# A change to a kernel

A Trainium2 kernel in raw Bass. Each change is traced through the code before it is run; then its result is given, and at the end why.

## The inputs

The reference program's inputs, by name, type and shape:

~~~text
x: float32 [16, 256, 256]
ctx_1024: float32 [16, 120, 256]
mask_Bx1xSxS2_ik1: int32 [16, 1, 256, 120]
L0_attn_pos_emb: float32 [2048, 256]
L0_attn_global_memory: float32 [1, 64, 256]
L0_attn_conv_w: float32 [256, 256, 4]
L0_attn_conv_b: float32 [256]
L0_attn_gate_w: float32 [512, 256]
L0_attn_gate_b: float32 [256]
L0_attn_out_w: float32 [256, 256]
L0_attn_out_b: float32 [256]
L0_xattn_Wq: float32 [256, 256]
L0_xattn_Wk: float32 [256, 256]
L0_xattn_Wv: float32 [256, 256]
L0_xattn_Wo: float32 [256, 256]
L0_ffn_router_w: float32 [8, 256]
L0_ffn_w1: float32 [8, 512, 256]
L0_ffn_w2: float32 [8, 256, 512]
L0_ffn_w3: float32 [8, 512, 256]
~~~

## The kernel

This version passes the check below. Parts that the changes do not touch are left out, as marked.

~~~python
from contextlib import ExitStack
import numpy as np
import concourse.bass as bass
from concourse import mybir
F32 = mybir.dt.float32
BF16 = mybir.dt.bfloat16
I32 = mybir.dt.int32
U32 = mybir.dt.uint32
ALU = mybir.AluOpType
ACT = mybir.ActivationFunctionType
AX_X = mybir.AxisListType.X
P = 128
D = 256
DT = D // P
H = 16
HD = D // H
HU = H // DT
NB = 16
S = 256
NT = S // P
TILES = NB * NT
G = 64
CK = 4
KX = 120
E = 8
HID = 512
HT = HID // P
TOKENS = NB * S
TOP = 2
N_ST = (TOP * TOKENS + E * (P - 1)) // P
SPARE = TOKENS + 1
GROUP = 16
EPS = 1e-5
SCALE = 1.0 / float(np.sqrt(HD))
Q_PARTS = (0, 0, 0, 1, 1, 2)
K_PARTS = (0, 1, 2, 0, 1, 0)
SLOTS = len(Q_PARTS)
KS = SLOTS * HD
class Memory:
    def __init__(self, nc, a, ctx):
        self.nc, self.a, self.ctx = nc, a, ctx
        self.xres = self.sb("xres", [P, TILES, D])
        self.ident = self.sb("ident", [P, P])
        self.neg_ident = self.sb("neg_ident", [P, P], BF16)
        self.eps = self.sb("eps", [P, 4])
        self.scores = [self.ps(f"ps_scores{i}", [P, HU, P]) for i in range(2)]
        self.turn = self.ps("ps_turn", [P, HU, P])
        self.half = [self.turn[:, 4 * g:4 * g + 4, :] for g in range(2)]
        self.out = self.ps("ps_out", [P, 4, P])
        self.misc = self.ps("ps_misc", [P, 512])
    def sb(self, name, shape, dt=F32, ctx=None):
        return (ctx or self.ctx).enter_context(self.nc.sbuf_tensor(name, shape, dt))
    def ps(self, name, shape):
        return self.ctx.enter_context(self.nc.psum_tensor(name, shape, F32))
    def sem(self, name):
        return self.ctx.enter_context(self.nc.semaphore(name))
def build(nc, a):
    with ExitStack() as ctx:
        m = Memory(nc, a, ctx)
        with ExitStack() as c:
            self_attention(m, c)
        m.w1s = m.sb("w1s", [P, E * DT, HID])
        m.w3s = m.sb("w3s", [P, E * DT, HID])
        m.w2s = m.sb("w2s", [P, E * HT, D])
        with ExitStack() as c:
            cross_attention(m, c)
        with ExitStack() as c:
            experts(m, c)
def self_attention(m, ctx):
# ... lines 70 to 72 left out
    UPR = 2 * DT * NT
    OPR = UPR // 2
    R = 2
    NP = NB // R
    GK = 3 * G
# ... lines 78 to 110 left out
    w_scr = [nc.dram_tensor(f"w_scr{i}", [3, D, R * S], BF16, kind="Internal").ap() for i in range(2)]
    g_scr = [nc.dram_tensor(f"g_scr{i}", [3, D, GK], BF16, kind="Internal").ap() for i in range(2)]
    x_first, first_in, const_in = sem("x_first"), sem("first_in"), sem("const_in")
    x_in = [sem("x_in0"), sem("x_in1")]
    pool_set, dve_set, bias_set = sem("pool_set"), sem("dve_set"), sem("bias_set")
    stats_done, mv_done, rstd_done, norm_done, w_done = (
        sem(n) for n in ("stats_done", "mv_done", "rstd_done", "norm_done", "w_done"))
    wT_made, wT_read, w_first, w_split = (sem(n) for n in ("wT_made", "wT_read", "w_first", "w_split"))
    row0_stored, row0_stacked, w_stored, w_stacked = (
        sem(n) for n in ("row0_stored", "row0_stacked", "w_stored", "w_stacked"))
    vl_done, xb_done, vg_done = sem("vl_done"), sem("xb_done"), sem("vg_done")
    mem_made, mem_read, conv_made, conv_read, gT_made, gT_read = (
# ... lines 123 to 130 left out
    N_FIRST, N_CONST = 2 * 16, 9 * 16
    side = [m.half[i].rearrange("p a b -> p (a b)") for i in range(2)]
    def unit(s):
        return s // 4, s // 2 % 2, s % 2
    def sync_program(sp):
        x_t = a["x"].rearrange("b (n p) d -> p (b n) d", p=P)
        def load_x(p):
            t = R * NT * p
            if p > 1:
                sp.wait_ge(x_in[p % 2], 16 * (p // 2))
            sp.dma_start(m.xres[:, t:t + R * NT, :], x_t[:, t:t + R * NT, :]).then_inc(x_in[p % 2], 16)
        def stack(dst, scratch, parts, loaded):
            for s, part in enumerate(parts):
                sp.dma_start(dst[s * HD:(s + 1) * HD], scratch[part].rearrange("(h d) t -> d h t", d=HD))\
                    .then_inc(loaded, 16)
        def stack_first_pair(r, stored, stacked):
            rows = w_scr[0][:, :, r * S:(r + 1) * S]
            sp.wait_ge(w_split, 3 * r + 3)
            sp.dma_start(rows.rearrange("c (k p) t -> p c k t", p=P), wp[:, :, :, r, :]).then_inc(stored, 16)
            sp.wait_ge(stored, 16)
            stack(qs[0][:, :, r, :], rows, Q_PARTS, stacked)
            stack(ks[0][:, :, r, :], rows, K_PARTS, stacked)
        def stack_w(p):
            i = p % 2
            sp.wait_ge(w_split, 3 * R * (p + 1))
            sp.wait_ge(w_stacked, 192 * p)
            sp.dma_start(w_scr[i].rearrange("c (k p) t -> p c k t", p=P), wp[:].rearrange("p c k r t -> p c k (r t)"))\
                .then_inc(w_stored, 16)
            sp.wait_ge(w_stored, 16 * p + 16)
            if p > 1:
                sp.wait_ge(scored, R * UPR * (p - 1))
            stack(qs[i][:].rearrange("k h r t -> k h (r t)"), w_scr[i], Q_PARTS, w_stacked)
            stack(ks[i][:].rearrange("k h r t -> k h (r t)"), w_scr[i], K_PARTS, w_stacked)
        def stack_g(p):
            i = p % 2
            sp.wait_ge(g_split, 3 * p + 3)
            if p > 0:
                sp.wait_ge(g_stacked, 96 * p)
            sp.dma_start(g_scr[i].rearrange("c (k p) t -> p c k t", p=P), gp[:]).then_inc(g_stored, 16)
            sp.wait_ge(g_stored, 16 * p + 16)
            if p > 1:
                sp.wait_ge(scored, R * UPR * (p - 1))
            stack(gs[i][:], g_scr[i], K_PARTS, g_stacked)
        sp.dma_start(m.xres[:, 0:NT, :], x_t[:, 0:NT, :]).then_inc(x_first, 16)
        sp.dma_start(m.ident[:], a["ident"]).then_inc(first_in, 16)
        sp.dma_start(pos[:], a["pos_emb"][0:S].rearrange("(n p) d -> p n d", p=P)).then_inc(first_in, 16)
        sp.dma_start(m.xres[:, NT:2 * NT, :], x_t[:, NT:2 * NT, :]).then_inc(x_in[0], 16)
        load_x(1)
        stack_first_pair(0, row0_stored, row0_stacked)
        stack_first_pair(1, w_stored, w_stacked)
        stack_g(0)
        for p in range(1, NP):
            if p < NP - 1:
                load_x(p + 1)
            stack_w(p)
            stack_g(p)
    def gpsimd_program(pool):
        def deviations(c):
            i = c % 2
            pool.wait_ge(mv_done, NT * c + NT)
            if c > 1:
                pool.wait_ge(norm_done, NT * (c - 1))
            pool.tensor_scalar(rstd[i][:], mv[i][:, :, 1:2], EPS, None, ALU.add).then_inc(rstd_done, 1)
            pool.wait_ge(rstd_done, 2 * c + 1)
            pool.tensor_tensor(rstd[i][:], rstd[i][:], m.eps[:, 0:1].unsqueeze(1).broadcast_to((P, NT, 1)),
                               ALU.pow).then_inc(rstd_done, 1)
        def add_pos(c):
            pool.wait_ge(norm_done, NT * c + NT)
            pool.tensor_tensor(w[c % 4][:], w[c % 4][:], pos[:], ALU.add).then_inc(w_done, 1)
        def add_out_bias(c):
            x = m.xres[:, NT * c:NT * c + NT, :]
            pool.wait_ge(norm_done, NT * c + NT)
            pool.tensor_tensor(x, x, out_b[:].unsqueeze(1).broadcast_to((P, NT, D)), ALU.add).then_inc(xb_done, 1)
        def split_w(c):
            r = c % R
            pool.wait_ge(w_first, c + 1)
            if c > 0:
                pool.wait_ge(w_split, 3 * c)
            pool.tensor_tensor(rest[:], wT[:, :, r, :], wp[:, 0, :, r, :], ALU.subtract).then_inc(w_split, 1)
            pool.wait_ge(w_split, 3 * c + 1)
            pool.tensor_copy(wp[:, 1, :, r, :], rest[:]).then_inc(w_split, 1)
            pool.wait_ge(w_split, 3 * c + 2)
            pool.tensor_tensor(wp[:, 2, :, r, :], rest[:], wp[:, 1, :, r, :], ALU.subtract).then_inc(w_split, 1)
        def values_of(c):
            i, g = c % 2, slice(0, G) if c % R == 0 else slice(G, P)
            pool.wait_ge(w_done, c + 1)
            if c > 1:
                pool.wait_ge(valued, UPR * (c - 1))
            pool.tensor_copy(vl[i][:, :, :, 0:HD], w[c % 4][:].rearrange("p n (h d) -> p n h d", d=HD))\
                .then_inc(vl_done, 1)
            pool.wait_ge(conv_read, c // R + 1)
            pool.wait_ge(vl_done, c + 1)
            pool.tensor_copy(vg[i][g, :, 0:HD], gn[g, :].rearrange("p (h d) -> p h d", d=HD)).then_inc(vg_done, 1)
            pool.wait_ge(vg_done, c + 1)
        def split_g(p):
            pool.wait_ge(g_first, p + 1)
            pool.tensor_tensor(grest[:], gT[:], gp[:, 0, :, :], ALU.subtract).then_inc(g_split, 1)
            pool.wait_ge(g_split, 3 * p + 1)
            pool.tensor_copy(gp[:, 1, :, :], grest[:]).then_inc(g_split, 1)
            pool.wait_ge(g_split, 3 * p + 2)
            pool.tensor_tensor(gp[:, 2, :, :], grest[:], gp[:, 1, :, :], ALU.subtract).then_inc(g_split, 1)
        def difference(b):
            pool.wait_ge(att_read, NT * b + NT)
            if b > 0:
                pool.wait_ge(half_done, b)
            pool.tensor_tensor(diffT[:], attT[:, 0:DT, :], attT[:, DT:2 * DT, :], ALU.subtract).then_inc(diff_done, 1)
        pool.memset(m.eps[:, 0:1], -0.5).then_inc(pool_set, 1)
        pool.wait_ge(pool_set, 1)
        deviations(0)
        for i in range(2):
            pool.memset(vl[i][:], 1.0).then_inc(pool_set, 1)
            pool.memset(vg[i][:], 1.0).then_inc(pool_set, 1)
        pool.wait_ge(first_in, N_FIRST)
        pool.wait_ge(pool_set, 5)
        add_pos(0)
        deviations(1)
        add_pos(1)
        split_w(0)
        pool.wait_ge(const_in, N_CONST)
        pool.tensor_scalar(gate_b[:], gate_b[:], 0.5, None, ALU.mult).then_inc(bias_set, 1)
        split_w(1)
        pool.wait_ge(w_split, 6)
        pool.tensor_copy(vg[0][G:P, :, 0:HD], memory[G:P, :].rearrange("p (h d) -> p h d", d=HD)).then_inc(pool_set, 1)
        pool.wait_ge(pool_set, 6)
        pool.tensor_copy(vg[1][0:G, :, 0:HD], memory[0:G, :].rearrange("p (h d) -> p h d", d=HD)).then_inc(pool_set, 1)
        pool.wait_ge(pool_set, 7)
        split_g(0)
        values_of(0)
        deviations(2)
        add_pos(2)
        for c in range(3):
            add_out_bias(c)
        for b in range(NB + 1):
            ahead, nxt, even = b + 3 < NB, b // R + 1 < NP, b % R == 0
            if ahead:
                deviations(b + 3)
                add_pos(b + 3)
            if b + 1 < NB:
# ... lines 269 to 279 left out
    def tensor_program(pe):
        def turn_w(c, bank):
            pe.wait_ge(w_done, c + 1)
            for k in range(DT):
                for n in range(NT):
                    mm = pe.transpose(bank[:, k * S + n * P:k * S + (n + 1) * P], w[c % 4][:, n, k * P:(k + 1) * P],
                                      m.ident[:])
            mm.then_inc(wT_made, 1)
        def compress(p):
            taps = [(k, t) for k in range(DT) for t in range(CK)]
            pe.wait_ge(wT_read, R * p + R)
            for n, (k, t) in enumerate(taps):
                mm = pe.matmul(m.misc[:, 0:D], wT[:, k, :, :].rearrange("p r (g t) -> p t (r g)", t=CK)[:, t, :],
                               conv_w[:, k, t, :], start=(n == 0), stop=(n == len(taps) - 1))
            mm.then_inc(conv_made, 1)
        def turn_g(p):
            pe.wait_ge(conv_read, p + 1)
            for k in range(DT):
                mm = pe.transpose(m.misc[:, k * P:(k + 1) * P], gn[:, k * P:(k + 1) * P], m.ident[:])
            mm.then_inc(gT_made, 1)
        def scores(b, s):
            n, kind, f = unit(s)
            p, r, U = b // R, b % R, UPR * b + s
            i = p % 2
            ps = m.scores[s % 2]
            keys = (lambda h: gs[i][:, f * HU + h, r * G:r * G + P]) if kind else \
                (lambda h: ks[i][:, f * HU + h, r, n * P:(n + 1) * P])
            queries = lambda h: qs[i][:, f * HU + h, r, n * P:(n + 1) * P]
            if s == 0 and b == 0:
                pe.wait_ge(row0_stacked, 192)
            elif s == 0:
                pe.wait_ge(w_stacked, 192 * p + 192)
            if s == 2:
                pe.wait_ge(g_stacked, 96 * p + 96)
            if U > 1:
                pe.wait_ge(exped, U - 1)
            for h in range(HU):
                mm = pe.matmul(ps[:, h, :], keys(h), queries(h), start=(h % 4 == 0), stop=False,
                               skip_group_check=True)
            if kind:
                pe.wait_ge(maxed, U)
                for h in range(HU):
                    mm = pe.matmul(m.turn[:, h, :], queries(h), keys(h), start=(h % 4 == 0), stop=(h % 4 == 3),
                                   skip_group_check=True)
            mm.then_inc(scored, 1)
        def subtract_max(b, s):
            pe.wait_ge(maxed, UPR * b + s + 1)
            for h in range(HU):
                mm = pe.matmul(m.scores[s % 2][:, h, :], rowmax[s % 2][:, h:h + 1].broadcast_to((P, P)),
                               m.neg_ident[:], start=False, stop=(h % 4 == 3), skip_group_check=True)
            mm.then_inc(shifted, 1)
        def values(b, s):
            n, kind, f = unit(s)
            i, U = b % 2, UPR * b + s
            if s == 0:
                pe.wait_ge(vl_done, b + 1)
                pe.wait_ge(vg_done, b + 1)
            if f == 0 and U > 0:
                pe.wait_ge(out_copied, U // 2)
            pe.wait_ge(exped, U + 1)
            for h in range(HU):
                v = vg[i][:, f * HU + h, :] if kind else vl[i][:, n, f * HU + h, :]
                j = h % 4
                mm = pe.matmul(m.out[32 * j:32 * j + 32, 2 * f + h // 4, :], v, probs[s % 2][:, h, :], start=True,
                               stop=True, tile_position=(0, 32 * j), skip_group_check=True)
            mm.then_inc(valued, 1)
        def turn_back(b, n, kind, bank):
            o = OPR * b + 2 * n + kind
            pe.wait_ge(out_copied, o + 1)
            for g in range(4):
                mm = pe.transpose(bank[:, g * P:(g + 1) * P], outT[kind][:, g, :], m.ident[:])
            mm.then_inc(back_made, 1)
        def turn_att(b, n, bank):
            pe.wait_ge(back_read, OPR * b + 2 * n + 2)
            for kind in range(2):
                for k in range(DT):
                    c = (kind * DT + k) * P
                    mm = pe.transpose(bank[:, c:c + P], att[n][kind][:, k * P:(k + 1) * P], m.ident[:])
            mm.then_inc(att_made, 1)
        def gate(b):
            pe.wait_ge(att_read, NT * b + NT)
            for o in range(DT):
                for c in range(2 * DT):
                    mm = pe.matmul(m.misc[:, o * S:(o + 1) * S], gate_w[:, c, o * P:(o + 1) * P], attT[:, c, :],
                                   start=(c == 0), stop=(c == 2 * DT - 1))
            mm.then_inc(gate_made, 1)
        def project(b):
            pe.wait_ge(mixed, b + 1)
            for n in range(NT):
                for k in range(DT):
                    mm = pe.matmul(m.misc[:, n * D:(n + 1) * D], mixT[:, k, n * P:(n + 1) * P], out_w[:, k, :],
                                   start=(k == 0), stop=(k == DT - 1))
            mm.then_inc(proj_made, 1)
        pe.wait_ge(first_in, N_FIRST)
        turn_w(0, m.misc)
        turn_w(1, side[1])
        pe.wait_ge(const_in, N_CONST)
        for k in range(DT):
            mm = pe.transpose(side[0][:, k * G:(k + 1) * G], memory[0:G, k * P:(k + 1) * P], m.ident[0:G, 0:G])
        mm.then_inc(mem_made, 1)
        compress(0)
        turn_g(0)
        pe.wait_ge(dve_set, 1)
        scores(0, 0)
        for b in range(NB + 1):
            p = b // R
            some, more, old, even, nxt = b < NB, b < NB - 1, b > 0, b % R == 0, b // R + 1 < NP
            if some:
                subtract_max(b, 0)
                scores(b, 1)
            if old:
                turn_back(b - 1, 1, 0, side[1])
                values(b - 1, UPR - 1)
            if some:
                subtract_max(b, 1)
                if old:
                    pe.wait_ge(att_read, NT * (b - 1) + 1)
                    pe.wait_ge(back_read, OPR * (b - 1) + 3)
                else:
                    pe.wait_ge(mem_read, 1)
                    pe.wait_ge(wT_read, 2)
                scores(b, 2)
            if nxt:
                if b > 1:
                    pe.wait_ge(proj_read, b - 1)
                if even:
                    if b == 0:
                        pe.wait_ge(gT_read, 1)
                    turn_w(b + 2, m.misc)
                else:
                    turn_g(p + 1)
            if some:
                values(b, 0)
            if some:
                subtract_max(b, 2)
                scores(b, 3)
            if old:
                if nxt and even:
                    pe.wait_ge(wT_read, b + 3)
                elif nxt:
                    pe.wait_ge(gT_read, p + 2)
                else:
                    pe.wait_ge(proj_read, b - 1)
                turn_back(b - 1, 1, 1, m.misc)
            if some:
                values(b, 1)
            if some:
                subtract_max(b, 3)
                scores(b, 4)
            if old:
                turn_att(b - 1, 1, m.misc)
            if nxt and even:
                turn_w(b + 3, side[1])
            if some:
                values(b, 2)
            if some:
                subtract_max(b, 4)
                scores(b, 5)
            if old:
                gate(b - 1)
            if some:
                turn_back(b, 0, 0, side[0])
                values(b, 3)
            if some:
                subtract_max(b, 5)
                pe.wait_ge(back_read, OPR * b + 1)
                if nxt and even:
                    pe.wait_ge(wT_read, b + 4)
                scores(b, 6)
            if nxt and even:
                if old:
                    pe.wait_ge(tanh_done, DT * b)
                compress(p + 1)
            if some:
                values(b, 4)
            if some:
                subtract_max(b, 6)
                scores(b, 7)
                if nxt and even:
                    pe.wait_ge(conv_read, p + 2)
                elif old:
                    pe.wait_ge(tanh_done, DT * b)
                turn_back(b, 0, 1, m.misc)
                values(b, 5)
            if some:
                subtract_max(b, 7)
            if more:
                scores(b + 1, 0)
            if old:
                if some:
                    pe.wait_ge(back_read, OPR * b + 2)
                project(b - 1)
            if some:
                turn_att(b, 0, side[0])
                values(b, 6)
    def scalar_program(act):
        def copy_wT(c, bank):
            act.wait_ge(wT_made, c + 1)
            if c > 1:
                act.wait_ge(w_split, 3 * (c - 2) + 1)
                act.wait_ge(conv_made, c // R)
            act.copy(wT[:, :, c % R, :], bank.rearrange("p (k t) -> p k t", k=DT)).then_inc(wT_read, 1)
        def first_w(c):
            p = c // R
            act.wait_ge(wT_read, c + 1)
            if p > 0:
                act.wait_ge(w_stored, 16 * p)
            if p == 1:
                act.wait_ge(row0_stored, 16)
            act.copy(wp[:, 0, :, c % R, :], wT[:, :, c % R, :]).then_inc(w_first, 1)
        def copy_gT(p):
            act.wait_ge(gT_made, p + 1)
            if p > 0:
                act.wait_ge(g_split, 3 * p)
            act.copy(gT[:].rearrange("p k (x g) -> p k x g", g=G)[:, :, 0:3:2, :],
                     m.misc[:, 0:DT * P].rearrange("p (k x g) -> p k x g", k=DT, g=G)).then_inc(gT_read, 1)
            act.wait_ge(gT_read, p + 1)
            if p > 0:
                act.wait_ge(g_stored, 16 * p)
            act.copy(gp[:, 0, :, :], gT[:]).then_inc(g_first, 1)
        def exponentials(b, s):
            U = UPR * b + s
            act.wait_ge(shifted, U + 1)
            if U > 1:
                act.wait_ge(valued, U - 1)
            act.activation(probs[s % 2][:], m.scores[s % 2][:], ACT.Exp, scale=SCALE).then_inc(exped, 1)
        def copy_out(b, s):
            U = UPR * b + s
            o = U // 2
            act.wait_ge(valued, U + 1)
            if o > 1:
                act.wait_ge(back_made, o - 1)
            act.copy(outT[o % 2][:], m.out[:]).then_inc(out_copied, 1)
        def copy_attT(b, n, bank):
            act.wait_ge(att_made, NT * b + n + 1)
            if b > 0:
                act.wait_ge(mixed, b)
            act.copy(attT[:, :, n * P:(n + 1) * P], bank.rearrange("p (k t) -> p k t", k=2 * DT)).then_inc(att_read, 1)
        def squash(b):
            act.wait_ge(gate_made, b + 1)
            if b > 0:
                act.wait_ge(half_done, b)
            for o in range(DT):
                act.activation(tanhT[:, o, :], m.misc[:, o * S:(o + 1) * S], ACT.Tanh, bias=gate_b[:, o:o + 1],
                               scale=0.5).then_inc(tanh_done, 1)
# ... lines 525 to 580 left out
    def vector_program(dve):
        def normalise(c):
            i = c % 2
            if c == 0:
                dve.wait_ge(x_first, 16)
            else:
                dve.wait_ge(x_in[c // R % 2], 16 * (c // R // 2 + 1))
            for n in range(NT):
                dve.bn_stats(stats[i][:, n, :], m.xres[:, NT * c + n, :]).then_inc(stats_done, 1)
            dve.wait_ge(stats_done, NT * c + NT)
            for n in range(NT):
                dve.bn_aggr(mv[i][:, n, :], stats[i][:, n, :]).then_inc(mv_done, 1)
        def apply_norm(c):
            dve.wait_ge(rstd_done, 2 * c + 2)
            if c > 3:
                dve.wait_ge(wT_made, c - 3)
                dve.wait_ge(vl_done, c - 3)
            for n in range(NT):
                dve.tensor_scalar(w[c % 4][:, n, :], m.xres[:, NT * c + n, :], mv[c % 2][:, n, 0:1],
                                  rstd[c % 2][:, n, :], ALU.subtract, ALU.mult).then_inc(norm_done, 1)
        def add_conv_bias(p):
            dve.wait_ge(conv_made, p + 1)
            if p > 0:
                dve.wait_ge(gT_made, p)
                dve.wait_ge(vg_done, R * p)
            dve.tensor_tensor(gn[:], m.misc[:, 0:D], conv_b[:], ALU.add).then_inc(conv_read, 1)
        def maxima(b, s):
            n, kind, f = unit(s)
            U = UPR * b + s
            dve.wait_ge(scored, U + 1)
            if U > 1:
                dve.wait_ge(shifted, U - 1)
            dve.tensor_reduce(rowmax[s % 2][:], m.turn[:] if kind else m.scores[s % 2][:], AX_X, ALU.max)\
                .then_inc(maxed, 1)
        def divide(b, n, kind, bank):
            o = OPR * b + 2 * n + kind
            sums = bank.rearrange("p (h d) -> p h d", h=H)
            dve.wait_ge(back_made, o + 1)
            if o > 1:
                dve.wait_ge(back_read, o - 1)
            dve.reciprocal(rec[kind][:], sums[:, :, HD:HD + 1]).then_inc(rec_done, 1)
            dve.wait_ge(rec_done, o + 1)
            if b > 0:
                dve.wait_ge(att_made, NT * (b - 1) + n + 1)
            dve.tensor_tensor(att[n][kind][:].rearrange("p (h d) -> p h d", d=HD), sums[:, :, 0:HD],
                              rec[kind][:].broadcast_to((P, H, HD)), ALU.mult).then_inc(back_read, 1)
        def mix_row(b):
            dve.wait_ge(tanh_done, DT * b + DT)
            dve.wait_ge(diff_done, b + 1)
            if b > 0:
                dve.wait_ge(proj_made, b)
            dve.scalar_tensor_tensor(mixT[:], tanhT[:], 1.0, diffT[:], ALU.add, ALU.mult).then_inc(half_done, 1)
            dve.wait_ge(half_done, b + 1)
            dve.scalar_tensor_tensor(mixT[:], mixT[:], 0.5, attT[:, DT:2 * DT, :], ALU.mult, ALU.add)\
                .then_inc(mixed, 1)
        def residual(b):
            x = m.xres[:, NT * b:NT * b + NT, :]
            dve.wait_ge(proj_made, b + 1)
            dve.wait_ge(xb_done, b + 1)
            dve.tensor_tensor(x, m.misc[:].rearrange("p (n d) -> p n d", n=NT), x, ALU.add).then_inc(proj_read, 1)
        normalise(0)
        apply_norm(0)
        normalise(1)
        apply_norm(1)
        dve.wait_ge(first_in, N_FIRST)
        dve.tensor_scalar(m.neg_ident[:], m.ident[:], -1.0, None, ALU.mult).then_inc(dve_set, 1)
        normalise(2)
        dve.wait_ge(const_in, N_CONST)
        add_conv_bias(0)
        apply_norm(2)
        maxima(0, 0)
        for b in range(NB + 1):
            some, more, old, even = b < NB, b < NB - 1, b > 0, b % R == 0
            ahead, nxt = b + 3 < NB, b // R + 1 < NP
            if some:
                maxima(b, 1)
            if old:
                divide(b - 1, 1, 0, side[1])
            if ahead:
                normalise(b + 3)
            if some:
                maxima(b, 2)
            if ahead:
                apply_norm(b + 3)
            if some:
                maxima(b, 3)
            if old:
                divide(b - 1, 1, 1, m.misc[:])
            if some:
                maxima(b, 4)
            if some:
                maxima(b, 5)
                divide(b, 0, 0, side[0])
            if some:
# ... lines 675 to 679 left out
            if some:
                maxima(b, 7)
                divide(b, 0, 1, m.misc[:])
            if more:
                maxima(b + 1, 0)
            if old:
# ... lines 686 to 692 left out
def cross_attention(m, ctx):
# ... lines 694 to 696 left out
    UPR = DT * NT
# ... lines 698 to 723 left out
    q_scr = [nc.dram_tensor(f"q_scr{i}", [3, D, S], BF16, kind="Internal").ap() for i in range(2)]
    k_scr = [nc.dram_tensor(f"k_scr{i}", [3, D, KX], BF16, kind="Internal").ap() for i in range(2)]
    const_in, pool_set, row_in = sem("const_in"), sem("pool_set"), sem("row_in")
    stats_done, mv_done, rstd_done, norm_done, zero_done = (
        sem(n) for n in ("stats_done", "mv_done", "rstd_done", "norm_done", "zero_done"))
# ... lines 729 to 738 left out
    N_CONST = 4 * 16
# ... lines 740 to 757 left out
        def stack(dst, scratch, parts):
            for s, part in enumerate(parts):
                sp.dma_start(dst[s * HD:(s + 1) * HD, :, :],
                             scratch[part].rearrange("(h d) t -> d h t", d=HD)).then_inc(stacked, 16)
# ... lines 762 to 786 left out
    def gpsimd_program(pool):
        def deviations(b):
            pool.wait_ge(mv_done, NT * b + NT)
            if b > 0:
                pool.wait_ge(norm_done, NT * b)
            pool.tensor_scalar(rstd[:], mv[:, :, 1:2], EPS, None, ALU.add).then_inc(rstd_done, 1)
            pool.wait_ge(rstd_done, 2 * b + 1)
            pool.tensor_tensor(rstd[:], rstd[:], m.eps[:, 0:1].unsqueeze(1).broadcast_to((P, NT, 1)),
                               ALU.pow).then_inc(rstd_done, 1)
        def make_zero(b):
            pool.wait_ge(row_in, 80 * b + 80)
            if b > 1:
                pool.wait_ge(masked, UPR * (b - 1))
            pool.tensor_scalar(zero[b % 2][:], mask[b % 2][:], 0.0, None, ALU.is_equal).then_inc(zero_done, 1)
        def split_row(b):
# ... lines 802 to 815 left out
            pool.tensor_tensor(kp[:, 2, :, :], rest[:, :, 0:KX], kp[:, 1, :, :], ALU.subtract).then_inc(k_split, 1)
        pool.memset(masked_score[:], 1e-9 / SCALE).then_inc(pool_set, 1)
        for i in range(2):
            pool.memset(vx[i][:], 1.0).then_inc(pool_set, 1)
        pool.wait_ge(pool_set, 3)
        deviations(0)
        deviations(1)
        split_row(0)
        make_zero(0)
        deviations(2)
        split_row(1)
        make_zero(1)
        for b in range(NB - 2):
            if b < NB - 3:
                deviations(b + 3)
            split_row(b + 2)
            make_zero(b + 2)
    def tensor_program(pe):
        def features(weights, xT, n):
            for o in range(DT):
                for k in range(DT):
                    mm = pe.matmul(m.misc[:, o * n:(o + 1) * n], weights[:, k, o * P:(o + 1) * P], xT[:, k, :],
                                   start=(k == 0), stop=(k == DT - 1))
            return mm
        def turn_n(b):
            pe.wait_ge(norm_done, NT * b + NT)
            for k in range(DT):
                for n in range(NT):
                    mm = pe.transpose(m.misc[:, k * S + n * P:k * S + (n + 1) * P], xn[:, n, k * P:(k + 1) * P],
                                      m.ident[:])
            mm.then_inc(nT_made, 1)
        def turn_c(b):
            pe.wait_ge(row_in, 80 * b + 80)
            for k in range(DT):
                mm = pe.transpose(m.misc[:, k * KX:(k + 1) * KX], ctx_n[b % 2][:, k * P:(k + 1) * P],
                                  m.ident[0:KX, 0:KX])
            mm.then_inc(cT_made, 1)
        def queries(b):
            pe.wait_ge(nT_read, b + 1)
            features(wq, nT, S).then_inc(q_made, 1)
        def keys(b):
            pe.wait_ge(cT_read, b + 1)
            features(wk, cT[b % 2], KX).then_inc(k_made, 1)
        def make_values(b):
            pe.wait_ge(cT_read, b + 1)
            for k in range(DT):
                mm = pe.matmul(m.misc[0:KX, 0:D], cT[b % 2][:, k, :], wv[:, k, :], start=(k == 0),
                               stop=(k == DT - 1))
            mm.then_inc(v_made, 1)
        def scores(b, s):
            n, f = s // DT, s % DT
            i, U = b % 2, UPR * b + s
            if s == 0:
                pe.wait_ge(stacked, 192 * b + 192)
            if U > 1:
                pe.wait_ge(exped, U - 1)
            for h in range(HU):
                mm = pe.matmul(m.scores[s % 2][:, h, 0:KX], qs[i][:, f * HU + h, n * P:(n + 1) * P],
                               ks[i][:, f * HU + h, :], start=(h % 4 == 0), stop=False, skip_group_check=True)
            mm.then_inc(scored, 1)
        def subtract_max(b, s):
            pe.wait_ge(maxed, UPR * b + s + 1)
            for g in range(2):
                mm = pe.matmul(m.scores[s % 2][:, 4 * g:4 * g + 4, 0:KX], m.neg_ident[:],
                               rowmax[s % 2][:, 4 * g:4 * g + 4].unsqueeze(2).broadcast_to((P, 4, KX)),
                               start=False, stop=True, skip_group_check=True)
            mm.then_inc(shifted, 1)
        def turn(b, s):
            U = UPR * b + s
            pe.wait_ge(exped, U + 1)
            for g in range(2):
                if U > 0:
                    pe.wait_ge(half_read[g], U)
                for h in range(4):
                    mm = pe.transpose(m.half[g][0:KX, h, :], probs[s % 2][:, 4 * g + h, 0:KX], m.ident[:])
                mm.then_inc(turned, 1)
        def values(b, s):
            f, U = s % DT, UPR * b + s
            if s == 0:
                pe.wait_ge(v_read, b + 1)
            pe.wait_ge(half_read[0], U + 1)
            pe.wait_ge(half_read[1], U + 1)
            if f == 0 and U > 0:
                pe.wait_ge(out_copied, U // 2)
            for h in range(HU):
                j = h % 4
                mm = pe.matmul(m.out[32 * j:32 * j + 32, 2 * f + h // 4, :], vx[b % 2][:, f * HU + h, :],
                               probsT[s % 2][0:KX, h, :], start=True, stop=True, tile_position=(0, 32 * j),
                               skip_group_check=True)
            mm.then_inc(valued, 1)
        def turn_back(b, n):
            pe.wait_ge(out_copied, NT * b + n + 1)
            for g in range(4):
                mm = pe.transpose(m.misc[:, g * P:(g + 1) * P], outT[n][:, g, :], m.ident[:])
            mm.then_inc(back_made, 1)
        def turn_att(b, n):
            pe.wait_ge(back_read, NT * b + n + 1)
            for k in range(DT):
                mm = pe.transpose(m.misc[:, k * P:(k + 1) * P], att[:, k * P:(k + 1) * P], m.ident[:])
            mm.then_inc(att_made, 1)
        def project(b, n):
            pe.wait_ge(att_read, NT * b + n + 1)
            for k in range(DT):
                mm = pe.matmul(m.misc[:, 0:D], attT[:, k, :], wo[:, k, :], start=(k == 0), stop=(k == DT - 1))
            mm.then_inc(proj_made, 1)
        pe.wait_ge(const_in, N_CONST)
        pe.wait_ge(pool_set, 3)
        turn_n(0)
        pe.wait_ge(nT_read, 1)
# ... lines 925 to 938 left out
        keys(1)
        scores(0, 0)
        for b in range(NB + 1):
            some, more, ahead, old = b < NB, b < NB - 1, b < NB - 2, b > 0
            if some:
                scores(b, 1)
            if old:
                if b > 1:
# ... lines 947 to 950 left out
            if some:
                subtract_max(b, 0)
                if old:
                    turn(b - 1, 3)
# ... lines 955 to 964 left out
            if some:
                scores(b, 2)
            if old:
                if ahead:
                    pe.wait_ge(nT_read, b + 3)
                turn_att(b - 1, 0)
            if some:
                subtract_max(b, 1)
                turn(b, 0)
            if ahead:
# ... lines 975 to 982 left out
            if some:
                scores(b, 3)
            if old:
                if ahead:
                    pe.wait_ge(cT_read, b + 3)
                project(b - 1, 0)
            if some:
                subtract_max(b, 2)
                turn(b, 1)
            if ahead:
# ... lines 993 to 997 left out
            if old:
# ... lines 999 to 1002 left out
                turn_back(b - 1, 1)
            if more:
                scores(b + 1, 0)
            if old:
                turn_att(b - 1, 1)
            if some:
                subtract_max(b, 3)
                turn(b, 2)
            if more:
                if old:
                    pe.wait_ge(att_read, NT * b)
# ... lines 1014 to 1018 left out
            if old:
                if more:
                    pe.wait_ge(v_read, b + 2)
                project(b - 1, 1)
    def scalar_program(act):
        def copy_nT(b):
            act.wait_ge(nT_made, b + 1)
            act.copy(nT[:], m.misc[:].rearrange("p (k t) -> p k t", k=DT)).then_inc(nT_read, 1)
        def copy_cT(b):
            act.wait_ge(cT_made, b + 1)
            act.copy(cT[b % 2][:], m.misc[:, 0:DT * KX].rearrange("p (k t) -> p k t", k=DT)).then_inc(cT_read, 1)
        def copy_q(b):
            act.wait_ge(q_made, b + 1)
            if b > 0:
                act.wait_ge(q_split, 3 * b)
            act.copy(qT[:], m.misc[:].rearrange("p (k t) -> p k t", k=DT)).then_inc(q_read, 1)
        def first_q(b):
            act.wait_ge(q_read, b + 1)
            if b > 0:
                act.wait_ge(q_stored, 16 * b)
            act.copy(qp[:, 0, :, :], qT[:]).then_inc(q_first, 1)
        def copy_k(b):
            act.wait_ge(k_made, b + 1)
            if b > 0:
                act.wait_ge(k_split, 3 * b)
            act.copy(kT[:], m.misc[:, 0:DT * KX].rearrange("p (k t) -> p k t", k=DT)).then_inc(k_read, 1)
            act.wait_ge(k_read, b + 1)
            if b > 0:
                act.wait_ge(k_stored, 16 * b)
            act.copy(kp[:, 0, :, :], kT[:]).then_inc(k_first, 1)
        def copy_v(b):
            act.wait_ge(v_made, b + 1)
            if b > 1:
                act.wait_ge(valued, UPR * (b - 1))
            act.copy(vx[b % 2][:, :, 0:HD], m.misc[0:KX, 0:D].rearrange("p (h d) -> p h d", d=HD))\
                .then_inc(v_read, 1)
        def exponentials(b, s):
            U = UPR * b + s
            act.wait_ge(shifted, U + 1)
            if U > 1:
                act.wait_ge(turned, 2 * (U - 1))
            act.activation(probs[s % 2][:, :, 0:KX], m.scores[s % 2][:, :, 0:KX], ACT.Exp, scale=SCALE)\
                .then_inc(exped, 1)
        def evacuate(b, s):
            U = UPR * b + s
            act.wait_ge(turned, 2 * U + 1)
            if U > 1:
                act.wait_ge(valued, U - 1)
            act.copy(probsT[s % 2][0:KX, 0:4, :], m.half[0][0:KX, :, :]).then_inc(half_read[0], 1)
        def copy_out(b, s):
            U = UPR * b + s
            o = U // 2
            act.wait_ge(valued, U + 1)
            if o > 1:
                act.wait_ge(back_made, o - 1)
            act.copy(outT[o % 2][:], m.out[:]).then_inc(out_copied, 1)
        def copy_attT(b, n):
            act.wait_ge(att_made, NT * b + n + 1)
            act.copy(attT[:], m.misc[:, 0:D].rearrange("p (k t) -> p k t", k=DT)).then_inc(att_read, 1)
        act.wait_ge(pool_set, 3)
        copy_nT(0)
        copy_cT(0)
# ... lines 1081 to 1089 left out
        for b in range(NB + 1):
            some, more, ahead, old = b < NB, b < NB - 1, b < NB - 2, b > 0
            if some:
                exponentials(b, 0)
# ... lines 1094 to 1116 left out
            if some:
                exponentials(b, 3)
                evacuate(b, 2)
            if more:
                copy_v(b + 1)
            if some:
                copy_out(b, 1)
    def vector_program(dve):
        def normalise(b):
            for n in range(NT):
                dve.bn_stats(stats[:, n, :], m.xres[:, NT * b + n, :]).then_inc(stats_done, 1)
            dve.wait_ge(stats_done, NT * b + NT)
            for n in range(NT):
                dve.bn_aggr(mv[:, n, :], stats[:, n, :]).then_inc(mv_done, 1)
        def apply_norm(b):
            dve.wait_ge(rstd_done, 2 * b + 2)
            if b > 0:
                dve.wait_ge(nT_made, b)
            for n in range(NT):
                dve.tensor_scalar(xn[:, n, :], m.xres[:, NT * b + n, :], mv[:, n, 0:1], rstd[:, n, :],
                                  ALU.subtract, ALU.mult).then_inc(norm_done, 1)
        def maxima(b, s):
            n, U = s // DT, UPR * b + s
            sc = m.scores[s % 2][:, :, 0:KX]
            if s == 0:
                dve.wait_ge(zero_done, b + 1)
            dve.wait_ge(scored, U + 1)
            dve.copy_predicated(sc, zero[b % 2][:, n, :].unsqueeze(1).broadcast_to((P, HU, KX)),
                                masked_score[:].unsqueeze(2).broadcast_to((P, HU, KX))).then_inc(masked, 1)
            dve.wait_ge(masked, U + 1)
            dve.tensor_reduce(rowmax[s % 2][:], sc, AX_X, ALU.max).then_inc(maxed, 1)
        def evacuate(b, s):
            U = UPR * b + s
            dve.wait_ge(turned, 2 * U + 2)
            if U > 1:
                dve.wait_ge(valued, U - 1)
            dve.tensor_copy(probsT[s % 2][0:KX, 4:8, :], m.half[1][0:KX, :, :]).then_inc(half_read[1], 1)
        def divide(b, n):
            t = NT * b + n
            sums = m.misc[:].rearrange("p (h d) -> p h d", h=H)
            dve.wait_ge(back_made, t + 1)
            dve.reciprocal(rec[:], sums[:, :, HD:HD + 1]).then_inc(rec_done, 1)
            dve.wait_ge(rec_done, t + 1)
            if t > 0:
                dve.wait_ge(att_made, t)
            dve.tensor_tensor(att[:].rearrange("p (h d) -> p h d", d=HD), sums[:, :, 0:HD],
                              rec[:].broadcast_to((P, H, HD)), ALU.mult).then_inc(back_read, 1)
        def residual(b, n):
            t = NT * b + n
            x = m.xres[:, t, :]
            dve.wait_ge(proj_made, t + 1)
            dve.tensor_tensor(x, m.misc[:, 0:D], x, ALU.add).then_inc(proj_read, 1)
        dve.wait_ge(pool_set, 3)
        normalise(0)
        apply_norm(0)
        normalise(1)
        apply_norm(1)
        normalise(2)
        apply_norm(2)
        maxima(0, 0)
        for b in range(NB + 1):
            some, more, ahead3, old = b < NB, b < NB - 1, b < NB - 3, b > 0
            if old:
                divide(b - 1, 0)
# ... lines 1181 to 1210 left out
def experts(m, ctx):
# ... lines 1212 to 1215 left out
    xn_dram = nc.dram_tensor("xn_rows", [TOKENS + P, D], F32, kind="Internal").ap()
    sum_dram = nc.dram_tensor("sum_rows", [TOKENS + P, D], F32, kind="Internal").ap()
# ... lines 1218 to 1222 left out
    def store_out(sp):
        out = m.a["out"].rearrange("b s d -> (b s) d").rearrange("(q n) d -> q (n d)", q=P)
        sums = sum_dram[0:TOKENS, :].rearrange("(q n) d -> q (n d)", q=P)
        sp.dma_start(out, sums).then_inc(out_stored, 16)
        sp.wait_ge(out_stored, 16)
    with nc.Block() as block:
        block.sync(store_out)
def route(m, ctx, xn_dram, sum_dram, slot_row, slot_share, tile_expert):
# ... lines 1231 to 1236 left out
    before = sb("before_sb", [P, P])
# ... lines 1238 to 1268 left out
    const_in, pool_set = sem("const_in"), sem("pool_set")
# ... lines 1270 to 1277 left out
    N_CONST = 7 * 16
    N_GROUPS = TOP * TILES // GROUP
# ... lines 1280 to 1289 left out
    def sync_program(sp):
# ... lines 1291 to 1300 left out
        for r in range(NB):
# ... lines 1302 to 1305 left out
            sp.dma_start(xn_t[:, NT * r:NT * r + NT, :], xb[i][:]).then_inc(stored[i], 16)
        sp.wait_ge(pool_set, 2)
        sp.dma_start(sum_t, m.xres[:]).then_inc(sums_stored, 16)
        sp.dma_start(sum_dram[TOKENS:, :], zeros[:]).then_inc(sums_stored, 16)
        sp.dma_start(xn_dram[TOKENS:, :], zeros[:]).then_inc(sums_stored, 16)
# ... lines 1311 to 1313 left out
    def gpsimd_program(pool):
        pool.memset(zeros[:], 0.0).then_inc(pool_set, 1)
        pool.memset(ones[:], 1.0).then_inc(pool_set, 1)
        for r in range(NB):
            i = r % 2
# ... lines 1319 to 1332 left out
    def tensor_program(pe):
        def router(r):
            pe.wait_ge(nT_read, r + 1)
            for n in range(NT):
                t = NT * r + n
                for k in range(DT):
                    mm = pe.matmul(logits[:, t * E:(t + 1) * E], nT[r % 2][:, k, n * P:(n + 1) * P],
                                   routerT[:, k, :], start=(k == 0), stop=(k == DT - 1), skip_group_check=True)
            mm.then_inc(logits_made, 1)
        pe.wait_ge(const_in, N_CONST)
        pe.wait_ge(pool_set, 2)
        for r in range(NB):
            i = r % 2
# ... lines 1346 to 1366 left out
    def scalar_program(act):
        for r in range(NB):
            i = r % 2
            act.wait_ge(nT_made, r + 1)
            if r > 1:
                act.wait_ge(logits_made, r - 1)
            act.copy(nT[i][:], m.half[i].rearrange("p (k n) t -> p k (n t)", k=DT)).then_inc(nT_read, 1)
        act.wait_ge(shifted, 1)
        act.activation(prob[:], tmp[:], ACT.Exp).then_inc(exped, 1)
    def vector_program(dve):
        def statistics(r):
            i = r % 2
            if r > 1:
                dve.wait_ge(norm_done, NT * (r - 1))
            for n in range(NT):
                dve.bn_stats(stats[i][:, n, :], m.xres[:, NT * r + n, :]).then_inc(stats_done, 1)
            dve.wait_ge(stats_done, NT * r + NT)
            for n in range(NT):
                dve.bn_aggr(mv[i][:, n, :], stats[i][:, n, :]).then_inc(mv_done, 1)
        steps = 0
        def step(ins):
            nonlocal steps
            steps += 1
            ins.then_inc(stepped, 1)
            dve.wait_ge(stepped, steps)
        dve.wait_ge(const_in, N_CONST)
        dve.wait_ge(pool_set, 2)
        statistics(0)
        for r in range(NB):
# ... lines 1396 to 1488 left out
def expert_tiles(m, ctx, xn_dram, sum_dram, slot_row, slot_share, tile_expert):
# ... lines 1490 to 1504 left out
    from_done, x_in, x_turned, xT_read, h_made, silu_done, gate_done = (
        sem(n) for n in ("from_done", "x_in", "x_turned", "xT_read", "h_made", "silu_done", "gate_done"))
    gate_turned, gT_read, y_made, y_scaled, to_done, share_done, y_added = (
        sem(n) for n in ("gate_turned", "gT_read", "y_made", "y_scaled", "to_done", "share_done", "y_added"))
    def gpsimd_program(pool):
        def gather(r):
            i = r % 2
            if r > 0:
                pool.wait_ge(x_in, 16 * r)
            pool.tensor_copy(from_row[i][:], slot_row[:, r:r + 1]).then_inc(from_done, 1)
            pool.wait_ge(from_done, r + 1)
            if r > 1:
                pool.wait_ge(x_turned, r - 1)
            pool.indirect_dma_start(xg[i][:], None, xn_dram, bass.IndirectOffsetOnAxis(ap=from_row[i][:], axis=0))\
                .then_inc(x_in, 16)
        def add_rows(r):
            i = r % 2
# ... lines 1522 to 1540 left out
    def tensor_program(pe):
        expert_reg = pe.alloc_register("expert")
        def expert_of(r):
            pe.reg_load(expert_reg, tile_expert[0:1, r:r + 1])
            return pe.snap(expert_reg, min_val=0, max_val=E - 1)
        def turn_x(r):
            pe.wait_ge(x_in, 16 * r + 16)
            if r > 0:
                pe.wait_ge(xT_read, r)
            for k in range(DT):
                mm = pe.transpose(x_ps[:, k, :], xg[r % 2][:, k * P:(k + 1) * P], m.ident[:])
            mm.then_inc(x_turned, 1)
        def hidden(r):
            expert = expert_of(r)
            pe.wait_ge(xT_read, r + 1)
            if r > 1:
                pe.wait_ge(gate_done, r - 1)
            for j, w in enumerate((m.w1s, m.w3s)):
                for k in range(DT):
                    mm = pe.matmul(h_ps[r % 2][:, j:j + 1, :], xgT[r % 2][:, k, :],
                                   w[:, bass.ds(expert * DT + k, 1), :], start=(k == 0), stop=(k == DT - 1))
            mm.then_inc(h_made, 1)
        def turn_gate(r):
            pe.wait_ge(gate_done, r + 1)
            if r > 0:
                pe.wait_ge(gT_read, r)
            for k in range(HT):
                mm = pe.transpose(g_ps[:, k, :], gate[r % 2][:, k * P:(k + 1) * P], m.ident[:])
            mm.then_inc(gate_turned, 1)
        def outputs(r):
            expert = expert_of(r)
            pe.wait_ge(gT_read, r + 1)
            if r > 0:
                pe.wait_ge(y_scaled, r)
            for k in range(HT):
                mm = pe.matmul(y_ps.unsqueeze(1), gT[r % 2][:, k, :], m.w2s[:, bass.ds(expert * HT + k, 1), :],
                               start=(k == 0), stop=(k == HT - 1))
            mm.then_inc(y_made, 1)
# ... lines 1579 to 1589 left out
        def copy_xT(r):
            act.wait_ge(x_turned, r + 1)
            if r > 1:
                act.wait_ge(h_made, r - 1)
            act.copy(xgT[r % 2][:], x_ps[:, 0:DT, :]).then_inc(xT_read, 1)
        def activate(r):
            act.wait_ge(h_made, r + 1)
            if r > 1:
                act.wait_ge(gate_done, r - 1)
            act.activation(silu[r % 2][:], h_ps[r % 2][:, 0, :], ACT.Silu).then_inc(silu_done, 1)
        def copy_gT(r):
            act.wait_ge(gate_turned, r + 1)
            if r > 1:
                act.wait_ge(y_made, r - 1)
            act.copy(gT[r % 2][:], g_ps).then_inc(gT_read, 1)
# ... lines 1605 to 1613 left out
        def multiply(r):
            dve.wait_ge(silu_done, r + 1)
            if r > 1:
                dve.wait_ge(gate_turned, r - 1)
            dve.tensor_tensor(gate[r % 2][:], h_ps[r % 2][:, 1, :], silu[r % 2][:], ALU.mult).then_inc(gate_done, 1)
        def scale(r):
            dve.wait_ge(y_made, r + 1)
            dve.wait_ge(share_done, r + 1)
            if r > 1:
                dve.wait_ge(y_added, 16 * (r - 1))
            dve.tensor_scalar(y[r % 2][:], y_ps, share[r % 2][:], None, ALU.mult).then_inc(y_scaled, 1)
# ... lines 1625 to 1655 left out
def kernel(**inputs):
    import concourse.bacc as bacc
    from concourse.bass_utils import run_bass_kernel_spmd
    nc = bacc.Bacc("TRN2", target_bir_lowering=False, num_devices=1)
    arrays = {f"in_{name}": array for name, array in layout(**inputs).items()}
    aps = {name[3:]: nc.dram_tensor(name, array.shape, mybir.dt.from_np(array.dtype), kind="ExternalInput").ap()
           for name, array in arrays.items()}
    aps["out"] = nc.dram_tensor("out", (NB, S, D), F32, kind="ExternalOutput").ap()
    build(nc, aps)
    return run_bass_kernel_spmd(nc, [arrays], core_ids=[0]).results[0]["out"]
~~~

## The check

Each version is built for the chip and then run in the instruction-level simulator with its race detector on. The run must end, and the outputs must be finite and agree with the reference within bounds. A version can fail by a data race, a semaphore race, a deadlock, NaN or inf, wrong values, a read of memory that it has not written, or a refusal by the build. The simulator fills memory that was never written with NaN and refuses most reads of bytes that still belong to an earlier tile.

## Change 1, to the kernel above

~~~diff
--- before.py
+++ after.py
@@ -172,13 +172,13 @@
                 sp.wait_ge(scored, R * UPR * (p - 1))
             stack(gs[i][:], g_scr[i], K_PARTS, g_stacked)
         sp.dma_start(m.xres[:, 0:NT, :], x_t[:, 0:NT, :]).then_inc(x_first, 16)
+        sp.dma_start(m.xres[:, NT:2 * NT, :], x_t[:, NT:2 * NT, :]).then_inc(x_in[0], 16)
         sp.dma_start(m.ident[:], a["ident"]).then_inc(first_in, 16)
         sp.dma_start(pos[:], a["pos_emb"][0:S].rearrange("(n p) d -> p n d", p=P)).then_inc(first_in, 16)
-        sp.dma_start(m.xres[:, NT:2 * NT, :], x_t[:, NT:2 * NT, :]).then_inc(x_in[0], 16)
+        stack_first_pair(0, row0_stored, row0_stacked)
         load_x(1)
-        stack_first_pair(0, row0_stored, row0_stacked)
+        stack_g(0)
         stack_first_pair(1, w_stored, w_stacked)
-        stack_g(0)
         for p in range(1, NP):
             if p < NP - 1:
                 load_x(p + 1)
@@ -235,13 +235,12 @@
                 pool.wait_ge(half_done, b)
             pool.tensor_tensor(diffT[:], attT[:, 0:DT, :], attT[:, DT:2 * DT, :], ALU.subtract).then_inc(diff_done, 1)
         pool.memset(m.eps[:, 0:1], -0.5).then_inc(pool_set, 1)
-        pool.wait_ge(pool_set, 1)
-        deviations(0)
         for i in range(2):
             pool.memset(vl[i][:], 1.0).then_inc(pool_set, 1)
             pool.memset(vg[i][:], 1.0).then_inc(pool_set, 1)
+        pool.wait_ge(pool_set, 5)
+        deviations(0)
         pool.wait_ge(first_in, N_FIRST)
-        pool.wait_ge(pool_set, 5)
         add_pos(0)
         deviations(1)
         add_pos(1)
@@ -385,13 +384,12 @@
             p = b // R
             some, more, old, even, nxt = b < NB, b < NB - 1, b > 0, b % R == 0, b // R + 1 < NP
             if some:
+                scores(b, 1)
                 subtract_max(b, 0)
-                scores(b, 1)
             if old:
                 turn_back(b - 1, 1, 0, side[1])
                 values(b - 1, UPR - 1)
             if some:
-                subtract_max(b, 1)
                 if old:
                     pe.wait_ge(att_read, NT * (b - 1) + 1)
                     pe.wait_ge(back_read, OPR * (b - 1) + 3)
@@ -399,6 +397,7 @@
                     pe.wait_ge(mem_read, 1)
                     pe.wait_ge(wT_read, 2)
                 scores(b, 2)
+                subtract_max(b, 1)
             if nxt:
                 if b > 1:
                     pe.wait_ge(proj_read, b - 1)
@@ -411,8 +410,8 @@
             if some:
                 values(b, 0)
             if some:
+                scores(b, 3)
                 subtract_max(b, 2)
-                scores(b, 3)
             if old:
                 if nxt and even:
                     pe.wait_ge(wT_read, b + 3)
@@ -424,8 +423,8 @@
             if some:
                 values(b, 1)
             if some:
+                scores(b, 4)
                 subtract_max(b, 3)
-                scores(b, 4)
             if old:
                 turn_att(b - 1, 1, m.misc)
             if nxt and even:
@@ -433,19 +432,19 @@
             if some:
                 values(b, 2)
             if some:
+                scores(b, 5)
                 subtract_max(b, 4)
-                scores(b, 5)
             if old:
                 gate(b - 1)
             if some:
                 turn_back(b, 0, 0, side[0])
                 values(b, 3)
             if some:
-                subtract_max(b, 5)
                 pe.wait_ge(back_read, OPR * b + 1)
                 if nxt and even:
                     pe.wait_ge(wT_read, b + 4)
                 scores(b, 6)
+                subtract_max(b, 5)
             if nxt and even:
                 if old:
                     pe.wait_ge(tanh_done, DT * b)
@@ -453,18 +452,18 @@
             if some:
                 values(b, 4)
             if some:
+                scores(b, 7)
                 subtract_max(b, 6)
-                scores(b, 7)
                 if nxt and even:
                     pe.wait_ge(conv_read, p + 2)
                 elif old:
                     pe.wait_ge(tanh_done, DT * b)
                 turn_back(b, 0, 1, m.misc)
                 values(b, 5)
-            if some:
-                subtract_max(b, 7)
             if more:
                 scores(b + 1, 0)
+            if some:
+                subtract_max(b, 7)
             if old:
                 if some:
                     pe.wait_ge(back_read, OPR * b + 2)
@@ -644,9 +643,9 @@
         apply_norm(1)
         dve.wait_ge(first_in, N_FIRST)
         dve.tensor_scalar(m.neg_ident[:], m.ident[:], -1.0, None, ALU.mult).then_inc(dve_set, 1)
-        normalise(2)
         dve.wait_ge(const_in, N_CONST)
         add_conv_bias(0)
+        normalise(2)
         apply_norm(2)
         maxima(0, 0)
         for b in range(NB + 1):
~~~

### Trace

1. The hunks, in order.
 - sync: the xres tiles 2:4 load (`x_in[0]`) is issued earlier; `stack_first_pair(0)` precedes `load_x(1)`; `stack_g(0)` precedes `stack_first_pair(1)`.
 - gpsimd: the eps memset and `deviations(0)` are regrouped; one wait for `pool_set` 5 replaces the waits for 1 and 5.
 - tensor: in every pair `scores(s+1)` now comes before `subtract_max(s)`, including `scores(b+1,0)` before `subtract_max(b,7)`. Touched: both score buffers, m.turn, `scored`, `shifted`, `maxed`, `exped`.
 - vector: `normalise(2)` moves behind `add_conv_bias(0)`.

2. Sync counts. `stack_first_pair(0)` waits w_split 3, stores, waits row0_stored 16, then adds 12*16 = 192 to row0_stacked. `stack_g(0)` waits g_split 3 and adds 96 to g_stacked. `stack_first_pair(1)` waits w_split 6 and brings w_stacked to 192. Each semaphore keeps its own total, and `stack_w(1)` still waits w_stacked 192. The destinations gs, qs row 1 and ks row 1 are disjoint, so the swap removes no needed order.

3. Does the late `load_x(1)` close a cycle? It needs w_split 3: turn_w(0), copy_wT(0), first_w(0), split_w(0). These need w_done 1, hence x_first and first_in, both issued earlier. normalise(2) needs x_in[1] = 16. Before it the vector queue needs only conv_made 1, and compress(0) needs wT_read 2 from chunk 1, whose load went out second. On gpsimd, split_w(1), split_g(0) and values_of(0) all precede `deviations(2)`. g_split 3 needs conv_read 1, gT_made and g_first, none of which needs x_in[1]. No cycle in printed lines.

4. gpsimd memsets: five increments (1 + 2*2) meet `pool.wait_ge(pool_set, 5)` before eps is read by pow. add_pos(0) keeps first_in. Later waits 6 and 7 match. This is as strong as before for eps.

5. Vector: stats[0] and mv[0] are rewritten by normalise(2) after apply_norm(0), which waited rstd_done 2, so gpsimd has finished reading mv[0]. add_conv_bias(0) waits conv_made 1 and const_in.

6. Banks. scores[0] and scores[1] take 4 KiB each, two banks apiece; turn two, out one, misc one: eight. scores(s+1) starts groups in the other buffer than subtract_max(s) adds to, so its start flags do not clear the bits of the open group. The Trainium skill's PSUM page limits the clearing to the bank written.

7. Overwrite of a score buffer. scores(b,1) waits exped 8b, so exponentials(b-1,7) has read scores[1]. scores(b,2) waits exped 8b+1; scores(b+1,0) waits exped 8b+7, which covers exponentials(b,6). Each needs a subtract_max issued earlier: the 8b+7 value needs subtract_max(b,6), placed before.

8. Overwrite of m.turn. Was a wait inside subtract_max needed? scores(b,2) has its own `pe.wait_ge(maxed, U)` = 8b+2, scores(b,3) has 8b+3, scores(b,7) 8b+7. turn_w(b+3, side[1]) follows subtract_max(b,3), maxed 8b+4, so maxima(b,3) has read turn. turn_back(b,0,0,side[0]) follows subtract_max(b,4). turn_att(b,0,side[0]) and the next trip's turn_back on side[1] follow subtract_max(b,7), maxed 8b+8. All remain covered.

9. Vector progress. maxima(U) waits scored U+1 and shifted U-1. For kind scores(3), maxed 3 needs maxima(2), which needs scored 3 and shifted 1: both earlier in PE order. At b=0, scores(0,2) needs maxed 2 and exped 1, given by scores(0,1) and subtract_max(0,0). At b=1, maxima(1,0), U=8, needs shifted 7, from subtract_max(0,6). rowmax reuse is closed by the same shifted wait. At b=15 `more` is false and subtract_max(15,7) still runs; b=16 runs neither.

10. Scalar progress. scores(b,2) now waits att_read 2b-1 before subtract_max(b,1). A cycle arises only if the scalar queue puts exponentials(b,1) ahead of copy_attT(b-1,0). Likewise scores(b,6) waits wT_read b+4 ahead of subtract_max(b,5), on even b; that hangs only if exponentials(b,5) precedes copy_wT(b+3). The calling order in scalar_program is left out, so this stays open. turn_att(b-1,0) is issued in the previous trip and turn_w(b+3) before values(b,2), so the producers run well ahead. back_read 4b+1 needs divide(b,0,0), behind maxima(b,5), which needs only scored and shifted 8b+4: satisfied.

11. w_stacked at scores(b+1,0): its rows are turned in the trip before, and stack_w(p) waits only scored 16(p-1). No printed link to subtract_max(b,7).

12. Weighing. No printed line shows a fault. The riskiest new access is scores(b,2) writing m.turn earlier, closed by `pe.wait_ge(maxed, U)` with the att_read and back_read waits. The residual risk is a hang through the unseen scalar order. A pass is expected.

Verdict before the run: it passes the check (chance of passing: 77 in 100).

### Result

The version passed the check. It also gave the right result on a Trainium2 chip.

## Why change 1 passed

A near version deadlocked:

~~~text
DeadlockException: Deadlock detected!
simulate(): machine quiescent with 19 timeline(s) still parked — deadlock:
  core 0 I-344: parked on SemWait { wait: SyncWait { sync_type: semaphore, id: 130, ant_name: Some("sa_g_first"), wait_mode: sem_ge_imm, wait_value: Some(1), wait_reg: None }, receive_overhead_ns: 35 }
  core 0 I-5964: parked on SemWait { wait: SyncWait { sync_type: semaphore, id: 128, ant_name: Some("sa_gT_made"), wait_mode: sem_ge_imm, wait_value: Some(1), wait_reg: None }, receive_overhead_ns: 8 }
[cut]
~~~

From that version to this one:

~~~diff
--- before.py
+++ after.py
@@ -177,6 +177,6 @@
         sp.dma_start(pos[:], a["pos_emb"][0:S].rearrange("(n p) d -> p n d", p=P)).then_inc(first_in, 16)
         stack_first_pair(0, row0_stored, row0_stacked)
+        load_x(1)
         stack_g(0)
-        load_x(1)
         stack_first_pair(1, w_stored, w_stacked)
         for p in range(1, NP):
@@ -644,7 +644,7 @@
         dve.wait_ge(first_in, N_FIRST)
         dve.tensor_scalar(m.neg_ident[:], m.ident[:], -1.0, None, ALU.mult).then_inc(dve_set, 1)
-        normalise(2)
         dve.wait_ge(const_in, N_CONST)
         add_conv_bias(0)
+        normalise(2)
         apply_norm(2)
         maxima(0, 0)
~~~

The easiest place to break is the start-up chain between the sync and vector queues. `normalise(2)` waits for `x_in[1]` at 16, which only `load_x(1)` supplies. `stack_g(0)` waits for `g_split` 3: `split_g(0)` needs `g_first`, `copy_gT(0)` needs `gT_made`, `turn_g(0)` needs `conv_read` 1, and `add_conv_bias(0)` on the vector queue gives that.

The near version put `load_x(1)` behind `stack_g(0)` and `normalise(2)` ahead of `add_conv_bias(0)`, which closes the loop. Its message fits: I-344 parked on `sa_g_first` at 1 is `pool.wait_ge(g_first, p + 1)` in `split_g(0)`, and I-5964 parked on `sa_gT_made` at 1 is `copy_gT(0)`. The vector and sync waits are likely among the cut lines.

This version breaks both links: `load_x(1)` stands after `stack_first_pair(0)`, which needs only `w_split` 3 and its own store, and `normalise(2)` follows `add_conv_bias(0)`. By the printed lines either move alone would do (not run). The rule comes from the code: each queue stops at its wait, so a load issued behind a wait must not feed that wait.

In the tensor hunks, `pe.wait_ge(maxed, U)` still guards `m.turn`, and each score buffer is rewritten only after its `exped` count.

The trace in hindsight. The forecast was right. Step 3 decided it, tracing `g_split` back to `conv_read` without `x_in[1]`.

Step 3, "needs only conv_made 1", is false: `const_in` 144, `first_in` 32 and earlier `x_in[0]` and `rstd_done` waits also precede it.

Step 10, "only if", is false: `scores(b, 2)` also waits `back_read` 4b-1, which needs `back_made` 4b-1 and so `out_copied` 4b-1 from the scalar queue. That copy behind `exponentials(b, 1)` would hang too. Its "satisfied" for `back_read` 4b+1 is unsupported for the same reason: `divide(b, 0, 0)` also waits `back_made` 4b+1, and so `out_copied` 4b+1 from `copy_out(b, 1)` on the scalar queue, whose place is not printed.

Step 11, "waits only scored 16(p-1)", is false: `stack_w(p)` also waits `w_split` 6(p+1), `w_stacked` 192p and `w_stored` 16p+16.

Step 10 rested on the left-out scalar order; the completed run settles that doubt as no hang.

To carry over. When loads and waits are reordered on one queue while another queue's consumer also moves, follow each wait back to the load that feeds it, and check that this load is not issued behind a wait depending on work at or behind that consumer in its queue.
